# A change to a kernel

A Trainium2 kernel in raw Bass. Each change is traced through the code before it is run; then its result is given, and at the end why.

## The inputs

The reference program's inputs, by name, type and shape:

~~~text
L0_attn_x: float32 [4, 512, 128]
L0_attn_WQ: float32 [128, 128]
L0_attn_WK: float32 [128, 128]
L0_attn_WV: float32 [128, 128]
L0_attn_WO: float32 [128, 128]
L0_ffn_Wr: float32 [128, 8]
L0_ffn_W1: float32 [8, 128, 512]
L0_ffn_b1: float32 [8, 512]
L0_ffn_W2: float32 [8, 512, 128]
L0_ffn_b2: float32 [8, 128]
L1_attn_ln1_g: float32 [128]
L1_attn_ln1_b: float32 [128]
L1_attn_Wq: float32 [128, 1024]
L1_attn_bq: float32 [1024]
L1_attn_Wk: float32 [128, 1024]
L1_attn_bk: float32 [1024]
L1_attn_Wv: float32 [128, 1024]
L1_attn_bv: float32 [1024]
L1_attn_Wg: float32 [128, 1024]
L1_attn_bg: float32 [1024]
L1_attn_decay_logit: float32 [16]
L1_attn_Wo: float32 [1024, 128]
L1_attn_bo: float32 [128]
L1_attn_ln2_g: float32 [128]
L1_attn_ln2_b: float32 [128]
L1_attn_W1: float32 [128, 512]
L1_attn_b1: float32 [512]
L1_attn_W2: float32 [512, 128]
L1_attn_b2: float32 [128]
L1_ffn_w1_w: float32 [512, 128]
L1_ffn_w1_s: float32 [512]
L1_ffn_w2_w: float32 [512, 128]
L1_ffn_w2_s: float32 [512]
L1_ffn_h1_w: float32 [512, 512]
L1_ffn_h1_s: float32 [512]
L1_ffn_h2_w: float32 [512, 512]
L1_ffn_h2_s: float32 [512]
L1_ffn_w3_w: float32 [128, 512]
L1_ffn_w3_s: float32 [128]
~~~

## The kernel

This version passes the check below. Parts that the changes do not touch are left out, as marked.

~~~python
from contextlib import ExitStack
import concourse.bass as bass
from concourse import mybir
ALU = mybir.AluOpType
ACT = mybir.ActivationFunctionType
AXX = mybir.AxisListType.X
F32 = mybir.dt.float32
F32R = mybir.dt.float32r
BF16 = mybir.dt.bfloat16
U32 = mybir.dt.uint32
P = 128
NB = 4
TB = 4
SEQ = TB * P
NT = NB * TB
H = 16
DK = P // H
NG = 4
E = 8
TOPK = 2
CAP = int(NB * SEQ * 1.25 / E)
SLOTS = TOPK * CAP
ST = SLOTS // P
HALF = SLOTS // 2
FF = 4
LF = 8
EPS = 1e-5
DUMP = E * SLOTS
NEG = -1e30
NM = 2 * NG
MXU = (0, 1, 3, 5)
OU = (2, 4, 6, 7)
RSU = 1 + 2 * TB
N_CONST = 4 * P + 16 + 2 * NT + 8 + 3
TURN2_AT = 5
COLS = [("ln1_g", 1), ("ln1_b", 1), ("ln2_g", 1), ("ln2_b", 1), ("bq", LF), ("bk", LF), ("bv", LF), ("bg", LF),
        ("decay_logit", LF), ("b1", FF), ("w1_s", FF), ("w2_s", FF), ("h1_s", FF), ("h2_s", FF), ("eb1", E * FF)]
COL = {}
# ... lines 39 to 42 left out
N_COLS = _at
ROWS = ["bo", "b2", "w3_s"] + [f"eb2_{e}" for e in range(E)]
ROW = {n: i for i, n in enumerate(ROWS)}
def TURN(b):
    return b * 3 + 3 if isinstance(b, int) and b == NB - 1 else b * 3 + 4
def VAR(b):
    return b * 4 + 4 if isinstance(b, int) and b == NB - 1 else b * 4 + 6
def build(nc, d):
    ctx = ExitStack()
    with ctx:
        def sb(name, shape, dt=F32):
            return ctx.enter_context(nc.sbuf_tensor(name, shape, dt))
        def sem(name):
            return ctx.enter_context(nc.semaphore(name))
        ps = ctx.enter_context(nc.psum_tensor("ps", [P, 8, 512], F32))
        X = sb("X", [P, NT, P])
# ... lines 59 to 63 left out
        slot_base = const[:, 4 * P:4 * P + 16]
        dump_row = const[:, 4 * P + 16:4 * P + 16 + 2 * NT]
        iota8 = const[:, 4 * P + 16 + 2 * NT:4 * P + 24 + 2 * NT]
        c0 = 4 * P + 24 + 2 * NT
        q_part, k_part, k_one = const[:, c0:c0 + 1], const[:, c0 + 1:c0 + 2], const[:, c0 + 2:c0 + 3]
        identb = sb("identb", [P, P], BF16)
# ... lines 70 to 73 left out
        mhalf = sb("mhalf", [P, 4])
        decay = sb("decay", [P, LF])
        wq = sb("wq", [P, P])
        wk = sb("wk", [P, P])
        wv = sb("wv", [P, P])
        wo = sb("wo", [P, P])
        WQS = sb("WQS", [P, H, 4, DK])
        WKS = sb("WKS", [P, H, 4, DK])
        xnT = sb("xnT", [P, NB * SEQ])
        V = sb("V", [P, TB * H, 32])
        rq = sb("rq", [P, SEQ], F32R)
        rk = sb("rk", [P, SEQ], F32R)
        QS = sb("QS", [P, 2, SEQ], F32R)
        KS = sb("KS", [P, 2, SEQ], F32R)
        QM = sb("QM", [P, 2, SEQ], F32R)
        mx = sb("mx", [P, TB, 4])
        MX = sb("MX", [P, TB, 4, 32], F32R)
        PT = sb("PT", [P, 4, TB, SEQ])
        rden = sb("rden", [P, TB * 4])
        O = sb("O", [P, TB, P])
        VR = sb("VR", [P, NT, P])
        OG = sb("OG", [P, SEQ])
        OT = sb("OT", [P, SEQ])
        stats = sb("stats", [P, 4, 6])
        mv = sb("mv", [P, 4, 2])
        veps = sb("veps", [P, 4])
        rstd = sb("rstd", [P, 4])
        xn = sb("xn", [P, TB, P])
        wr = sb("wr", [P, E])
        xn2T = sb("xn2T", [P, SEQ])
        lg = sb("lg", [P, TB, E])
        top = sb("top", [P, TB, 8])
# ... lines 106 to 108 left out
        ohb = sb("ohb", [P, 8, 8], BF16)
        seen = sb("seen", [P, TB + 1, 16])
        seenb = sb("seenb", [P, TB, 16], BF16)
        rank = sb("rank", [P, 8, 8])
        sel = sb("sel", [P, 8, 8])
        keep = sb("keep", [P, 8])
        pos = sb("pos", [P, 8])
        pos2 = sb("pos2", [P, 8])
        posS = sb("posS", [P, 8], U32)
        posG = sb("posG", [P, 2 * NT], U32)
        dl = sb("dl", [P, TB])
        ex = sb("ex", [P, TB])
        w1t = sb("w1t", [P, TB])
        wts = sb("wts", [P, 2 * NT])
        zero = sb("zero", [P, 10 * P])
        W1 = sb("W1", [P, 2, FF * P])
        W2 = sb("W2", [P, 2, FF, P])
        XS = sb("XS", [P, 2, ST, P])
        XST = sb("XST", [P, 2, SLOTS])
        HT = sb("HT", [P, 2, FF, SLOTS])
        YS = zero[:, :].rearrange("p (s j n) -> p s j n", s=2, n=P)
        G = HT[:, :, :, :].rearrange("p s f n -> p (s f n)")[:, 0:2 * NT * P].rearrange("p (n c) -> p n c", c=P)
        lw = {n: sb("lw_" + n, [P, LF * P]) for n in ("Wq", "Wk", "Wv", "Wg")}
        lwo = sb("lwo", [P, LF, P])
        lw1 = sb("lw1", [P, FF * P])
        lw2 = sb("lw2", [P, FF, P])
        fw1 = sb("fw1", [P, FF * P])
        fw2 = sb("fw2", [P, FF * P])
        fh1 = sb("fh1", [P, FF, FF * P])
        fh2 = sb("fh2", [P, FF, FF * P])
        fw3 = sb("fw3", [P, FF, P])
        u = VR[:, 0 * TB:1 * TB, :]
        ubo = VR[:, 1 * TB:2 * TB, :]
        r = VR[:, 2 * TB:3 * TB, :]
        rx = VR[:, 3 * TB:4 * TB, :]
        aT = sb("aT", [P, SEQ])
        vs = xnT[:, 0:0 + 2 * SEQ].rearrange("p (a n) -> p a n", a=2)
        gs = xnT[:, 2 * SEQ:2 * SEQ + 2 * SEQ].rearrange("p (a n) -> p a n", a=2)
        Vflat = V[:, :, :].rearrange("p n k -> p (n k)")
        kv = OG[:, :]
        st = Vflat[:, 0:0 + 2 * SEQ].rearrange("p (a n) -> p a n", a=2)
        qg = Vflat[:, 2 * SEQ:2 * SEQ + 2 * SEQ].rearrange("p (a n) -> p a n", a=2)
        xp = O[:, :, :]
        aT2 = xn2T[:, :]
        sl = XST[:, :, 0:SEQ]
        oT = PT[:, 0:2, :, :].rearrange("p i j n -> p (i j) n")
        hA = PT[:, 2, :, :]
        hB = PT[:, 3, :, :]
        yo = sb("yo", [P, TB, P])
        xs_dram = nc.dram_tensor("xs_dram", [DUMP + TOPK * NB * SEQ, P], F32, kind="Internal").ap()
        ys_dram = nc.dram_tensor("ys_dram", [DUMP, P], F32, kind="Internal").ap()
        x_in = [sem(f"x_in{b}") for b in range(NB)]
        par_in = sem("par_in")
        w0_in = sem("w0_in")
        w1_in = sem("w1_in")
        setup = sem("setup")
        bfc = sem("bfc")
        dve0 = sem("dve0")
        var0, rs0, xn0, tp0, tc0, vp0, vc0 = (sem(n) for n in ("var0", "rs0", "xn0", "tp0", "tc0", "vp0", "vc0"))
        l0 = sem("l0")
        lA = sem("lA")
        rs_full, rs_free = sem("rs_full"), sem("rs_free")
        parts = sem("parts")
        mx_done = sem("mx_done")
        m_full, m_done = sem("m_full"), sem("m_done")
        ts_full, exp_done = sem("ts_full"), sem("exp_done")
        pv_done, v_ready = sem("pv_done"), sem("v_ready")
        varA, rsA, xnA = sem("varA"), sem("rsA"), sem("xnA")
        og_done, lT = sem("og_done"), sem("lT")
        e_full, e_done = sem("e_full"), sem("e_done")
        oh_done, dl_done, ex_done, pos_done = sem("oh_done"), sem("dl_done"), sem("ex_done"), sem("pos_done")
        zeroed, scattered = sem("zeroed"), sem("scattered")
        ew_in = [sem(f"ew_in{s}") for s in range(2)]
        xs_in = [sem(f"xs_in{s}") for s in range(2)]
        xt_full, xt_done = sem("xt_full"), sem("xt_done")
        h_full, h_done = sem("h_full"), sem("h_done")
        y_full, y_done = sem("y_full"), sem("y_done")
        ys_out = [sem(f"ys_out{s}") for s in range(2)]
        gathered, rows_here = sem("gathered"), sem("rows_here")
        lC = sem("lC")
        v_paced, g_paced = sem("v_paced"), sem("g_paced")
        varC, rsC, lnC = sem("varC"), sem("rsC"), sem("lnC")
        t_full, t_done = sem("t_full"), sem("t_done")
# ... lines 192 to 199 left out
        y_out, out_done = sem("y_out"), sem("out_done")
        bank = [ps[:, i, :] for i in range(8)]
        tp_bank = bank[7]
        def tiles(ap):
            return ap.rearrange("p (t n) -> p t n", n=P)
        block = ctx.enter_context(nc.Block())
        @block.sync
        def _(sp):
            x_v = d["x"].rearrange("(b t p) n -> b p t n", t=TB, p=P)
            for b in range(NB):
                sp.dma_start(X[:, b * TB:(b + 1) * TB, :], x_v[b]).then_inc(x_in[b], 16)
                if b == 0:
                    sp.dma_start(const[:, :], d["const"]).then_inc(par_in, 16)
                    sp.dma_start(cols[:, :], d["cols"]).then_inc(par_in, 16)
                    for t, n in ((wq, "WQ"), (wk, "WK"), (wv, "WV"), (wo, "WO"), (wr, "Wr")):
                        sp.dma_start(t[:, :], d[n]).then_inc(w0_in, 16)
            for i, n in enumerate(("bo", "b2", "w3_s")):
                sp.dma_start(rows[:, i, :], d[n].partition_broadcast(P)).then_inc(w1_in, 16)
            for e in range(E):
                sp.dma_start(rows[:, 3 + e, :], d["eb2"][e].partition_broadcast(P)).then_inc(w1_in, 16)
            sp.wait_ge(setup, 3)
            zv = xs_dram[0:DUMP, :].rearrange("(p r) n -> p (r n)", p=P)
            for i in range(4):
                sp.dma_start(zv[:, i * 10 * P:(i + 1) * 10 * P], zero[:, :]).then_inc(zeroed, 16)
            for n in ("Wq", "Wk", "Wv", "Wg"):
                sp.dma_start(lw[n][:, :], d[n]).then_inc(w1_in, 16)
            sp.dma_start(lwo[:, :, :], d["Wo"].rearrange("(f p) n -> p f n", p=P)).then_inc(w1_in, 16)
            for t, n in ((lw1, "W1"), (fw1, "w1_w"), (fw2, "w2_w")):
                sp.dma_start(t[:, :], d[n]).then_inc(w1_in, 16)
            for t, n in ((lw2, "W2"), (fh1, "h1_w"), (fh2, "h2_w"), (fw3, "w3_w")):
                sp.dma_start(t[:, :, :], d[n].rearrange("(f p) n -> p f n", p=P)).then_inc(w1_in, 16)
            with sp.Fori(0, E // 2) as it:
                for s in range(2):
                    x = it * 2 + s
                    sp.wait_ge(y_full, x + 1)
                    sp.dma_start(W1[:, s, :], d["eW1"][bass.ts(x, P), :]).then_inc(ew_in[s], 16)
                    sp.dma_start(W2[:, s, :, :], d["eW2"][bass.ts(x, FF * P), :]
                                 .rearrange("(f p) n -> p f n", p=P)).then_inc(ew_in[s], 16)
                    sp.wait_ge(scattered, 16 * TOPK * NT)
                    sp.wait_ge(xt_full, x + 1)
                    sp.dma_start(XS[:, s, :, :], xs_dram[bass.ts(x, SLOTS), :]
                                 .rearrange("(j p) n -> p j n", p=P)).then_inc(xs_in[s], 16)
            with sp.Fori(0, NB) as b:
                sp.wait_ge(y_out, b + 1)
                sp.dma_start(d["out"][bass.ts(b, SEQ), :].rearrange("(t p) n -> p t n", p=P),
                             yo[:, :, :]).then_inc(out_done, 16)
            sp.wait_ge(out_done, 16 * NB)
        @block.gpsimd
        def _(g):
            g.memset(zero[:, :], 0.0).then_inc(setup, 1)
            g.memset(mhalf[:, :], -0.5).then_inc(setup, 1)
            g.memset(V[:, :, :], 0.0).then_inc(setup, 1)
            g.memset(WQS[:, :, 3:4, :], 0.0).then_inc(setup, 1)
            g.memset(WKS[:, :, 3:4, :], 0.0).then_inc(setup, 1)
            g.memset(onesb[:, :], 1.0).then_inc(setup, 1)
            g.memset(seen[:, TB, :], 0.0).then_inc(setup, 1)
            g.wait_ge(w0_in, 80)
            for c in range(3):
                g.tensor_copy(WQS[:, :, c, :], wq[:, :].rearrange("p (h k) -> p h k", k=DK)).then_inc(setup, 1)
                g.tensor_copy(WKS[:, :, c, :], wk[:, :].rearrange("p (h k) -> p h k", k=DK)).then_inc(setup, 1)
            g.wait_ge(setup, 13)
            g.memset(V[:, :, DK:DK + 1], 1.0).then_inc(setup, 1)
            g.wait_ge(setup, 14)
            def rsqrt(seen_sem, done_sem, value):
                g.wait_ge(seen_sem, value)
                g.tensor_tensor(rstd[:, :], veps[:, :], mhalf[:, :], ALU.pow).then_inc(done_sem, 1)
            for b in range(NB):
                rsqrt(var0, rs0, b + 1)
            g.wait_ge(zeroed, 64)
            with g.Fori(0, NB) as b:
                rsqrt(varA, rsA, b + 1)
                g.wait_ge(pos_done, b + 1)
                g.sem_inc(g_paced, 1)
                for t in range(TB):
                    for k in range(TOPK):
                        g.indirect_dma_start(
                            out=xs_dram, out_offset=bass.IndirectOffsetOnAxis(ap=posS[:, 2 * t + k:2 * t + k + 1], axis=0),
                            in_=xn[:, t, :], in_offset=None).then_inc(scattered, 16)
            g.wait_ge(ys_out[0], 16 * E // 2)
            g.wait_ge(ys_out[1], 16 * E // 2)
            def gather(b):
                for i in range(2 * TB):
                    c = b * 2 * TB + i
                    g.indirect_dma_start(
                        out=G[:, c, :], out_offset=None, in_=ys_dram,
                        in_offset=bass.IndirectOffsetOnAxis(ap=posG[:, c:c + 1], axis=0)).then_inc(gathered, 16)
            def gather_end(b):
                g.wait_ge(gathered, 16 * 2 * TB * (b + 1))
                g.sem_inc(rows_here, 1)
            def add_bo(c):
                g.wait_ge(u_in, c + 1)
                g.tensor_tensor(ubo[:, :, :], u[:, :, :],
                                rows[:, ROW["bo"]:ROW["bo"] + 1, :].to_broadcast([P, TB, P]), ALU.add).then_inc(ubo_done, 1)
            def add_b2(c):
                g.wait_ge(rx_in, c + 1)
                g.tensor_tensor(rx[:, :, :], rx[:, :, :],
                                rows[:, ROW["b2"]:ROW["b2"] + 1, :].to_broadcast([P, TB, P]), ALU.add).then_inc(rx_done, 1)
            gather(0)
            gather_end(0)
            rsqrt(varC, rsC, 1)
            rsqrt(varC, rsC, 2)
            add_bo(0)
            gather(1)
            gather_end(1)
            rsqrt(varC, rsC, 3)
            rsqrt(varC, rsC, 4)
            gather(2)
            rsqrt(varC, rsC, 5)
            add_b2(0)
            add_bo(1)
# ... lines 310 to 312 left out
            def layer1(b, attn, prep):
                rsqrt(varC, rsC, VAR(b))
                if attn:
                    rsqrt(varC, rsC, VAR(b) + 1)
                    add_b2(b + 1)
                if prep:
                    rsqrt(varC, rsC, VAR(b) + 2)
                    rsqrt(varC, rsC, VAR(b) + 3)
                    add_bo(b + 2)
            with g.Fori(0, NB - 2) as b:
                layer1(b, True, True)
            layer1(NB - 2, True, False)
            layer1(NB - 1, False, False)
        @block.scalar
        def _(act):
            act.wait_ge(par_in, 32)
            act.activation(identb[:, :], const[:, 0:P], ACT.Copy).then_inc(bfc, 1)
            act.activation(maskb[:, :], const[:, P:2 * P], ACT.Copy).then_inc(bfc, 1)
            act.activation(maskTb[:, :], const[:, 2 * P:3 * P], ACT.Copy).then_inc(bfc, 1)
            act.activation(trib[:, :], tri_f, ACT.Copy).then_inc(bfc, 1)
            act.activation(decay[:, :], cols[:, COL["decay_logit"]:COL["decay_logit"] + LF], ACT.Sigmoid).then_inc(bfc, 1)
            act.wait_ge(setup, 14)
            for b in range(NB):
                act.wait_ge(tp0, b + 1)
                act.activation(xnT[:, b * SEQ:(b + 1) * SEQ], bank[b % 2], ACT.Copy).then_inc(tc0, 1)
                act.wait_ge(vp0, b + 1)
                act.activation(VR[:, b * TB:(b + 1) * TB, :], tiles(bank[2 + b % 2]), ACT.Copy).then_inc(vc0, 1)
            def round_parts(b, g):
                slot = (g * RSU) % 2
                act.wait_ge(rs_full, b * NG * RSU + g * RSU + 1)
                act.activation(rq[:, :], ps[:, 2 * slot, :], ACT.Identity).then_inc(parts, 1)
                act.activation(rk[:, :], ps[:, 2 * slot + 1, :], ACT.Identity, bias=k_one).then_inc(parts, 1)
            def gate_exp(tb):
                act.wait_ge(dl_done, tb + 1)
                act.activation(ex[:, :], dl[:, :], ACT.Exp).then_inc(ex_done, 1)
            def store_sums(b, g):
                act.wait_ge(pv_done, b * 2 * NG + 2 * g + 4)
                act.activation(OG[:, :], bank[6], ACT.Identity).then_inc(og_done, 1)
            def attention(b, tail, following):
                act.activation(V[:, :, 0:DK], VR[:, bass.ts(b, TB), :].rearrange("p t (h k) -> p (t h) k", k=DK),
                               ACT.Identity).then_inc(v_ready, 1)
                for g in range(NG):
                    if g < NG - 1:
                        round_parts(b, g + 1)
                    elif following:
                        round_parts(b + 1, 0)
                    for i in range(4):
                        hh = g * 4 + i
                        if i % 2 == 0:
                            act.wait_ge(pv_done, b * 2 * NG + hh // 2 + 1)
                        for j in range(TB):
                            n = hh * TB + j
                            act.wait_ge(ts_full, b * H * TB + n + 1)
                            act.activation(PT[:, i, j, j * P:SEQ], ps[:, 4 + n % 2, 0:SEQ - j * P], ACT.Exp,
                                           scale=float(DK) ** -0.5).then_inc(exp_done, 1)
                        if g and i == 1:
                            store_sums(b, g - 1)
                    if tail and g == 1:
                        gate_exp(b - 1)
                store_sums(b, NG - 1)
            act.wait_ge(vc0, NB)
            round_parts(0, 0)
            attention(0, False, True)
            with act.Fori(1, NB - 1) as b:
                attention(b, True, True)
            attention(NB - 1, True, False)
            gate_exp(NB - 1)
            with act.Fori(0, E // 2) as it:
                for s in range(2):
                    x = it * 2 + s
                    for f in range(FF):
                        act.wait_ge(h_full, x * FF + f + 1)
                        act.activation(HT[:, s, f, :].rearrange("p (a n) -> p a n", a=2),
                                       ps[:, 2 * (f % 2):2 * (f % 2) + 2, 0:HALF], ACT.Gelu,
                                       bias=cols[:, bass.ds(x * FF + (COL["eb1"] + f), 1)]).then_inc(h_done, 1)
                    act.wait_ge(y_done, x + 2)
                    act.dma_start(ys_dram[bass.ts(x, SLOTS), :].rearrange("(j p) n -> p j n", p=P),
                                  YS[:, s, :, :]).then_inc(ys_out[s], 16)
            def col(name, f=0):
                return cols[:, COL[name] + f:COL[name] + f + 1]
            def turned(n, dst, **kw):
                act.wait_ge(t_full, n)
                act.activation(dst, bank[4], ACT.Identity, **kw).then_inc(t_done, 1)
            def attn_in(n):
                turned(n, aT[:, :], scale=col("ln1_g"), bias=col("ln1_b"))
            def ffn_in(n):
                turned(n, aT2, scale=col("ln2_g"), bias=col("ln2_b"))
            def vg(c, f):
                if f >= 2:
                    act.wait_ge(k_done, c * LF + f - 1)
                    act.wait_ge(q_done, c * LF + f - 1)
                act.wait_ge(qkvg, c * 4 * LF + 4 * f + 1)
                act.activation(vs[:, f % 2, :], bank[0], ACT.Identity, bias=col("bv", f)).then_inc(v_done, 1)
                act.wait_ge(qkvg, c * 4 * LF + 4 * f + 3)
                act.activation(gs[:, f % 2, :], bank[2], ACT.Sigmoid, bias=col("bg", f)).then_inc(g_done, 1)
            def layer1(b, attn, prep):
                def hidden(n, dst, **kw):
                    act.wait_ge(hid_full, b * 12 + n + 1)
                    act.activation(dst, bank[6 + n % 2], ACT.Gelu, **kw).then_inc(hid_done, 1)
# ... lines 412 to 422 left out
                for f in range(FF):
                    act.wait_ge(a_full, b * 2 * FF + 2 * f + 1)
                    if f >= 2:
                        act.wait_ge(a_done, b * FF + f - 1)
                    act.activation(sl[:, f % 2, :], bank[f % 2], ACT.Silu, scale=col("w1_s", f)).then_inc(sl_done, 1)
                for f in range(FF):
                    hidden(4 + f, hB[:, f, :], scale=col("h1_s", f))
# ... lines 430 to 439 left out
            ffn_in(3)
            with act.Fori(0, NB - 2) as b:
                layer1(b, True, True)
            layer1(NB - 2, True, False)
            layer1(NB - 1, False, False)
        @block.vector
        def _(v):
            v.sem_inc(rs_free, 2)
            v.sem_inc(exp_done, 2)
            v.sem_inc(pv_done, 2)
            v.sem_inc(hid_done, 1)
            v.sem_inc(xt_done, 1)
            v.sem_inc(h_done, 2)
            v.sem_inc(y_done, 1)
            v.sem_inc(y_full, 2)
            v.sem_inc(xt_full, 2)
            class Order:
                def __init__(self, s, n, it):
                    self.s, self.n, self.it, self.k = s, n, it, 0
                def __call__(self, ins):
                    self.k += 1
                    ins.then_inc(self.s, 1)
                    v.wait_ge(self.s, self.it * self.n + self.k)
            def ln_stats(src, link, var_s):
                v.sem_inc(v_paced, 1)
                for t in range(TB):
                    ins = v.bn_stats(stats[:, t, :], src(t))
                link(ins)
                v.sem_inc(v_paced, 1)
                for t in range(TB):
                    ins = v.bn_aggr(mv[:, t, :], stats[:, t, :])
                link(ins)
                v.tensor_scalar(veps[:, :], mv[:, :, 1], EPS, None, ALU.add).then_inc(var_s, 1)
            def ln_apply(src, dst, rs_s, value, done):
                v.wait_ge(rs_s, value)
                for t in range(TB):
                    ins = v.tensor_scalar(dst(t), src(t), mv[:, t, 0:1], rstd[:, t:t + 1], ALU.subtract, ALU.mult)
                ins.then_inc(done, 1)
            def layernorm(src, dst, link, var_s, rs_s, value, done):
                ln_stats(src, link, var_s)
                ln_apply(src, dst, rs_s, value, done)
            o0 = Order(l0, 0, 0)
            for b in range(NB):
                v.wait_ge(x_in[b], 16)
                if b:
                    v.wait_ge(tp0, b)
                layernorm(lambda t: X[:, b * TB + t, :], lambda t: xn[:, t, :], o0, var0, rs0, b + 1, xn0)
            v.wait_ge(setup, 14)
            v.wait_ge(par_in, 32)
            v.memset(MX[:, :, :, :].bitcast(F32), 0.0).then_inc(l0, 1)
            v.wait_ge(l0, 2 * NB + 1)
            NLA = 2 * NG
            NLT = 22
            def make_parts(b, g):
                u0 = g * RSU
                slot = u0 % 2
                v.wait_ge(parts, b * 2 * NG + 2 * g + 2)
                v.scalar_tensor_tensor(out=QS[:, g % 2, :], in0=rq[:, :].bitcast(F32), scalar=q_part,
                                       in1=ps[:, 2 * slot, :], op0=ALU.mult, op1=ALU.add)
                v.scalar_tensor_tensor(out=KS[:, g % 2, :], in0=rk[:, :].bitcast(F32), scalar=k_part,
                                       in1=ps[:, 2 * slot + 1, :], op0=ALU.mult, op1=ALU.add).then_inc(rs_free, 1)
            def row_max(b, g, n):
                t, hp = n // 2, n % 2
                use = g * RSU + 1 + n
                slot = use % 2
                v.wait_ge(rs_full, b * NG * RSU + use + 1)
                v.tensor_reduce(mx[:, t, 2 * hp:2 * hp + 2], ps[:, 2 * slot:2 * slot + 2, 0:(t + 1) * P],
                                AXX, ALU.max).then_inc(rs_free, 1)
            def minus_max(b, g, link):
                v.wait_ge(rs_free, b * NG * RSU + (g + 1) * RSU + 2)
                link(v.tensor_scalar(MX[:, :, :, 24], mx[:, :, :], -1.0, None, ALU.mult))
                v.scalar_tensor_tensor(out=MX[:, :, :, 25], in0=mx[:, :, :], scalar=-1.0,
                                       in1=MX[:, :, :, 24].bitcast(F32), op0=ALU.mult,
                                       op1=ALU.subtract).then_inc(mx_done, 1)
            def add_max(b, g):
                v.wait_ge(m_full, b * NM + MXU[g] + 1)
                v.tensor_tensor(QM[:, g % 2, :], QS[:, g % 2, :].bitcast(F32), tp_bank, ALU.add).then_inc(m_done, 1)
            def attention(b, tail, following):
                link = Order(lA, NLA, b)
                def normalise(g):
                    v.wait_ge(m_full, b * NM + OU[g] + 1)
                    o = tp_bank.rearrange("p (t i k) -> p t i k", t=TB, i=4)
                    rd = rden[:, :].rearrange("p (t i) -> p t i", t=TB)
                    link(v.reciprocal(rd, o[:, :, :, DK]))
                    for t in range(TB):
                        ins = v.tensor_tensor(
                            O[:, t, g * 32:(g + 1) * 32].rearrange("p (i k) -> p i k", k=DK), o[:, t, :, 0:DK],
                            rd[:, t, :].rearrange("p (i a) -> p i a", a=1).to_broadcast([P, 4, DK]), ALU.mult)
                    ins.then_inc(m_done, 1)
                for g in range(NG):
                    minus_max(b, g, link)
                    add_max(b, g)
                    unit = (b, g + 1) if g < NG - 1 else (b + 1, 0) if following else None
                    if unit:
                        make_parts(*unit)
                    for n in range(8):
                        if unit:
                            row_max(*unit, n)
                        if n == 5 and g:
                            normalise(g - 1)
                        if tail and (g, n) in TAIL_AT:
                            tail(TAIL_AT[g, n])
                normalise(NG - 1)
                assert link.k == NLA, link.k
            TAIL_AT = {(0, 1): "turn", (0, 5): "stats", (0, 6): "norm", (1, 1): "turn2", (1, 5): "choose", (2, 1): "place"}
            def tail_of(b):
                link = Order(lT, NLT, b)
                def xt(t):
                    return X[:, bass.ds(b * TB + t, 1), :].rearrange("p a n -> p (a n)")
                def piece(name):
                    parts_of[name]()
                def turn():
                    v.wait_ge(e_full, b * 5 + 1)
                    v.tensor_copy(OT[:, :], tp_bank).then_inc(e_done, 1)
                def stats_():
                    v.wait_ge(e_full, b * 5 + 2)
                    xb = X[:, bass.ts(b, TB), :]
                    v.tensor_tensor(xb, tiles(tp_bank), xb, ALU.add).then_inc(e_done, 1)
                    v.wait_ge(e_done, b * 5 + 2)
                    ln_stats(xt, link, varA)
                def norm():
                    v.wait_ge(scattered, b * 16 * TOPK * TB)
                    ln_apply(xt, lambda t: xn[:, t, :], rsA, b + 1, xnA)
                def turn2():
                    v.wait_ge(e_full, b * 5 + 3)
                    v.tensor_copy(xn2T[:, :], tp_bank).then_inc(e_done, 1)
# ... lines 566 to 626 left out
            with v.Fori(0, E // 2) as it:
                for s in range(2):
                    x = it * 2 + s
                    v.wait_ge(xt_full, x + 3)
                    v.tensor_copy(XST[:, s, 0:512], bank[6])
                    v.tensor_copy(XST[:, s, 512:SLOTS], bank[7][:, 0:P]).then_inc(xt_done, 1)
                    v.wait_ge(y_full, x + 3)
                    v.wait_ge(ys_out[s], it * 16)
# ... lines 635 to 637 left out
            def prepare(c, ln, link):
                def tile_x(t):
                    return X[:, bass.ds(c * TB + t, 1), :].rearrange("p a n -> p (a n)")
                def combine():
                    v.wait_ge(rows_here, c + 1)
                    for k in range(2):
                        for t in range(TB):
                            xt = tile_x(t)
                            gt = G[:, bass.ds(c * 2 * TB + (2 * t + k), 1), :].rearrange("p a n -> p (a n)")
                            wt = wts[:, bass.ds(c * 2 * TB + (2 * t + k), 1)]
                            ins = v.scalar_tensor_tensor(out=xt, in0=gt, scalar=wt, in1=xt, op0=ALU.mult, op1=ALU.add)
                        link(ins)
                def stats1():
                    ln_stats(tile_x, link, varC)
                def apply1(first=isinstance(c, int) and c == 0):
                    if not first:
                        v.wait_ge(ubo_done, c)
                    ln_apply(tile_x, lambda t: u[:, t, :], rsC, ln + 1, u_in)
                def stats2():
                    v.wait_ge(u_in, c + 1)
                    ln_stats(lambda t: u[:, t, :], link, varC)
                def apply2():
                    ln_apply(lambda t: u[:, t, :], lambda t: xp[:, t, :], rsC, ln + 2, lnC)
# ... lines 661 to 677 left out
            def residual(c, row, ln, link):
                v.wait_ge(row_full, row)
                v.wait_ge(ubo_done, c + 1)
                v.tensor_tensor(r[:, :, :], tiles(bank[5]), ubo[:, :, :], ALU.add).then_inc(row_done, 1)
                v.wait_ge(row_done, row)
                ln_stats(lambda t: r[:, t, :], link, varC)
                v.tensor_tensor(rx[:, :, :], r[:, :, :], X[:, bass.ts(c, TB), :], ALU.add).then_inc(rx_in, 1)
                ln_apply(lambda t: r[:, t, :], lambda t: xn[:, t, :], rsC, ln + 1, lnC)
            def layer1(b, attn, prep, link):
                xb = X[:, bass.ts(b, TB), :]
                def tile_x(t):
                    return X[:, bass.ds(b * TB + t, 1), :].rearrange("p a n -> p (a n)")
                def second():
                    v.wait_ge(row_full, b * 3 + 2)
                    v.wait_ge(rx_done, b + 1)
                    v.tensor_tensor(xb, tiles(bank[5]), rx[:, :, :], ALU.add).then_inc(row_done, 1)
                    v.wait_ge(row_done, b * 3 + 2)
                    ln_stats(tile_x, link, varC)
                def second_apply():
                    ln_apply(tile_x, lambda t: xn[:, t, :], rsC, VAR(b), lnC)
# ... lines 698 to 707 left out
                for f in range(FF):
                    v.wait_ge(a_full, b * 2 * FF + 2 * f + 2)
                    v.wait_ge(sl_done, b * FF + f + 1)
                    v.scalar_tensor_tensor(out=hA[:, f, :], in0=bank[2 + f % 2],
                                           scalar=cols[:, COL["w2_s"] + f:COL["w2_s"] + f + 1],
                                           in1=sl[:, f % 2, :], op0=ALU.mult, op1=ALU.mult).then_inc(a_done, 1)
                if attn:
                    residual(b + 1, b * 3 + 3, VAR(b), link)
                if prep:
                    for piece in prepare(b + 2, VAR(b) + 1, link):
                        piece()
                v.wait_ge(row_full, b * 3 + (4 if attn else 3))
                v.wait_ge(out_done, b * 16)
                v.tensor_tensor(yo[:, :, :], tiles(bank[5]),
                                rows[:, ROW["w3_s"]:ROW["w3_s"] + 1, :].to_broadcast([P, TB, P]),
                                ALU.mult).then_inc(row_done, 1)
                v.wait_ge(row_done, b * 3 + (4 if attn else 3))
                v.tensor_tensor(yo[:, :, :], yo[:, :, :], xb, ALU.add).then_inc(y_out, 1)
            link = Order(lP, 0, 0)
# ... lines 727 to 729 left out
            for f in range(LF):
                attend(0, f, link)
                if f >= 2 and pieces:
                    pieces.pop(0)()
            residual(0, 1, 4, link)
            NLC = LF + 2 + 2 + 2 + 4
            with v.Fori(0, NB - 2) as b:
                link = Order(lC, NLC, b)
                layer1(b, True, True, link)
                assert link.k == NLC, link.k
            link = Order(lE, 0, 0)
            layer1(NB - 2, True, False, link)
            layer1(NB - 1, False, False, link)
        @block.tensor
        def _(pe):
            pe.wait_ge(par_in, 32)
            pe.wait_ge(w0_in, 80)
            for b in range(NB):
                pe.wait_ge(xn0, b + 1)
                if b >= 2:
                    pe.wait_ge(tc0, b - 1)
                for t in range(TB):
                    mm = pe.transpose(bank[b % 2][:, t * P:(t + 1) * P], xn[:, t, :], ident)
                mm.then_inc(tp0, 1)
                pe.wait_ge(tc0, b + 1)
                if b >= 2:
                    pe.wait_ge(vc0, b - 1)
                for t in range(TB):
                    c = (b * TB + t) * P
                    mm = pe.matmul(bank[2 + b % 2][:, t * P:(t + 1) * P], xnT[:, c:c + P], wv[:, :], start=True, stop=True)
                mm.then_inc(vp0, 1)
            pe.wait_ge(setup, 14)
            pe.wait_ge(bfc, 4)
            pe.wait_ge(vc0, NB)
            def tail_of(b):
                def piece(name):
                    if name == "turn":
                        for t in range(TB):
                            mm = pe.transpose(tp_bank[:, t * P:(t + 1) * P], O[:, t, :], ident)
                    elif name == "wo":
                        pe.wait_ge(e_done, b * 5 + 1)
                        for t in range(TB):
                            mm = pe.matmul(tp_bank[:, t * P:(t + 1) * P], OT[:, t * P:(t + 1) * P], wo[:, :],
                                           start=True, stop=True)
                    elif name == "turn2":
                        pe.wait_ge(xnA, b + 1)
                        for t in range(TB):
                            mm = pe.transpose(tp_bank[:, t * P:(t + 1) * P], xn[:, t, :], ident)
                    elif name == "logits":
                        pe.wait_ge(e_done, b * 5 + 3)
                        for t in range(TB):
                            mm = pe.matmul(tp_bank[:, t * E:(t + 1) * E], xn2T[:, t * P:(t + 1) * P], wr[:, :],
                                           start=True, stop=True)
                    else:
                        pe.wait_ge(oh_done, b + 1)
                        pe.wait_ge(e_done, b * 5 + 4)
                        for t in range(TB):
                            c = slice(t * 16, (t + 1) * 16)
                            pe.matmul(tp_bank[:, c], trib[:, :], ohb[:, 2 * t:2 * t + 2, :].rearrange("p k e -> p (k e)"),
                                      start=True, stop=False)
                            mm = pe.matmul(tp_bank[:, c], onesb[:, :], seenb[:, t, :], start=False, stop=True)
                    mm.then_inc(e_full, 1)
                return piece
            def slot_of(b, use):
                pe.wait_ge(rs_free, b * NG * RSU + use + 1)
                return use % 2
            def project(b, g):
                s = slot_of(b, g * RSU)
                x = xnT[:, bass.ts(b, SEQ)]
                pe.matmul(ps[:, 2 * s, :], WQS[:, 4 * g:4 * g + 4, :, :].rearrange("p h c k -> p (h c k)"), x,
                          start=True, stop=True)
                pe.matmul(ps[:, 2 * s + 1, :], WKS[:, 4 * g:4 * g + 4, :, :].rearrange("p h c k -> p (h c k)"), x,
                          start=True, stop=True).then_inc(rs_full, 1)
            def row_scores(b, g, n):
                t, hp = n // 2, n % 2
                s = slot_of(b, g * RSU + 1 + n)
                if n == 0:
                    pe.wait_ge(rs_free, b * NG * RSU + g * RSU + 3)
                for a in range(2):
                    i = 2 * hp + a
                    pe.matmul(ps[:, 2 * s + a, 0:(t + 1) * P], QS[32 * i:32 * i + 32, g % 2, t * P:(t + 1) * P],
                              KS[32 * i:32 * i + 32, g % 2, 0:(t + 1) * P], start=True, stop=False)
                    mm = pe.matmul(ps[:, 2 * s + a, t * P:(t + 1) * P], identb[:, :], maskb[:, :],
                                   start=False, stop=True)
                mm.then_inc(rs_full, 1)
            def attention(b, tail, following):
                def claim(m, e):
                    pe.wait_ge(m_done, b * NM + m)
                    if tail:
                        pe.wait_ge(e_done, (b - 1) * 5 + e)
                def turn_max(g):
                    claim(MXU[g], (0, 2, 4, 5)[g])
                    pe.wait_ge(mx_done, b * NG + g + 1)
                    for t in range(TB):
                        mm = pe.transpose(tp_bank[:, t * P:(t + 1) * P],
                                          MX[:, t, :, :].rearrange("p i c -> p (i c)").bitcast(F32), ident)
                    mm.then_inc(m_full, 1)
                def key_scores(g, i, js):
                    for j in js:
                        n = (g * 4 + i) * TB + j
                        pe.wait_ge(exp_done, b * H * TB + n + 1)
                        pe.matmul(ps[:, 4 + n % 2, 0:SEQ - j * P], KS[32 * i:32 * i + 32, g % 2, j * P:(j + 1) * P],
                                  QM[32 * i:32 * i + 32, g % 2, j * P:SEQ], start=True, stop=False)
                        pe.matmul(ps[:, 4 + n % 2, 0:P], identb[:, :], maskTb[:, :],
                                  start=False, stop=True).then_inc(ts_full, 1)
                def values(g, p, js):
                    if 0 in js:
                        pe.wait_ge(exp_done, b * H * TB + (4 * g + 2 * p + 2) * TB + 2)
                        if p == 0:
                            pe.wait_ge(v_ready, b + 1)
                            pe.wait_ge(og_done, b * NG + g)
                    for j in js:
                        for i in (2 * p, 2 * p + 1):
                            mm = pe.matmul(bank[6][32 * i:32 * i + 32, j * P:SEQ], V[:, j * H + g * 4 + i, :],
                                           PT[:, i, j, j * P:SEQ], start=(j == 0), stop=(j == TB - 1),
                                           skip_group_check=True)
                    if TB - 1 in js:
                        mm.then_inc(pv_done, 1)
                def turn_out(g):
                    claim(OU[g], (3, 5, 5, 5)[g])
                    pe.wait_ge(og_done, b * NG + g + 1)
                    for t in range(TB):
                        mm = pe.transpose(tp_bank[:, t * P:(t + 1) * P], OG[:, t * P:(t + 1) * P], ident)
                    mm.then_inc(m_full, 1)
                def piece(m, e, name):
                    if tail:
                        claim(m, e)
                        tail(name)
                for g in range(NG):
                    unit = (b, g + 1) if g < NG - 1 else (b + 1, 0) if following else None
                    if unit:
                        project(*unit)
                    turn_max(g)
                    pe.wait_ge(m_done, b * NM + MXU[g] + 1)
                    for i in range(4):
                        before = (g, 0) if i >= 2 else (g - 1, 1) if g else None
                        if i == 1 and g < 3:
                            piece((1, 2, 4)[g], (0, 2, 4)[g], ("turn", "turn2", "ranks")[g])
                        if i == 3:
# ... lines 869 to 876 left out
                        if before:
                            values(*before, (0,) if i % 2 == 0 else (1, 2, 3))
                values(NG - 1, 1, range(TB))
                turn_out(NG - 1)
            project(0, 0)
            for n in range(8):
                row_scores(0, 0, n)
            attention(0, None, True)
            with pe.Fori(1, NB - 1) as b:
                attention(b, tail_of(b - 1), True)
# ... lines 887 to 918 left out
            def turn(n, src):
                pe.wait_ge(lnC, n)
                pe.wait_ge(t_done, n - 1)
                for t in range(TB):
                    mm = pe.transpose(bank[4][:, t * P:(t + 1) * P], src[:, t, :], ident)
                mm.then_inc(t_full, 1)
            def to_rows(row, src, w, n):
                pe.wait_ge(row_done, row - 1)
                for t in range(TB):
                    for f in range(n):
                        mm = pe.matmul(bank[5][:, t * P:(t + 1) * P], src[:, f, t * P:(t + 1) * P], w[:, f, :],
                                       start=(f == 0), stop=(f == n - 1))
                mm.then_inc(row_full, 1)
            def project1(c, f):
                for m, (n, done) in enumerate((("Wv", v_done), ("Wk", k_done), ("Wg", g_done), ("Wq", q_done))):
                    pe.wait_ge(done, c * LF + f)
                    pe.matmul(bank[m], lw[n][:, f * P:(f + 1) * P], aT[:, :], start=True, stop=True).then_inc(qkvg, 1)
            def layer1(b, attn, prep):
                def hidden(n, products):
                    pe.wait_ge(hid_done, b * 12 + n)
                    for i, (w, x) in enumerate(products):
                        mm = pe.matmul(bank[6 + n % 2], w, x, start=(i == 0), stop=(i == len(products) - 1))
                    mm.then_inc(hid_full, 1)
# ... lines 942 to 1004 left out
    at = 4 * P
# ... lines 1006 to 1020 left out
def kernel(**inputs):
# ... lines 1022 to 1044 left out
    d = {k[3:]: nc.dram_tensor(k, v.shape, mybir.dt.from_np(v.dtype), kind="ExternalInput").ap() for k, v in arrays.items()}
    d["out"] = nc.dram_tensor("out_dram", (NT * P, P), F32, kind="ExternalOutput").ap()
# ... lines 1047 to 1050 left out
~~~

## The check

Each version is built for the chip and then run in the instruction-level simulator with its race detector on. The run must end, and the outputs must be finite and agree with the reference within bounds. A version can fail by a data race, a semaphore race, a deadlock, NaN or inf, wrong values, a read of memory that it has not written, or a refusal by the build. The simulator fills memory that was never written with NaN and refuses most reads of bytes that still belong to an earlier tile.

## Change 1, to the kernel above

~~~diff
--- before.py
+++ after.py
@@ -86,6 +86,7 @@
         QS = sb("QS", [P, 2, SEQ], F32R)
         KS = sb("KS", [P, 2, SEQ], F32R)
         QM = sb("QM", [P, 2, SEQ], F32R)
+        KP = sb("KP", [P, 2, 4, SEQ], F32R)
         mx = sb("mx", [P, TB, 4])
         MX = sb("MX", [P, TB, 4, 32], F32R)
         PT = sb("PT", [P, 4, TB, SEQ])
@@ -121,13 +122,16 @@
         w1t = sb("w1t", [P, TB])
         wts = sb("wts", [P, 2 * NT])
         zero = sb("zero", [P, 10 * P])
-        W1 = sb("W1", [P, 2, FF * P])
-        W2 = sb("W2", [P, 2, FF, P])
-        XS = sb("XS", [P, 2, ST, P])
-        XST = sb("XST", [P, 2, SLOTS])
+        PTflat = PT[:, :, :, :].rearrange("p i j n -> p (i j n)")
+        _w, _x = 2 * FF * P, 2 * SLOTS
+        W1 = PTflat[:, 0:_w].rearrange("p (s n) -> p s n", s=2)
+        W2 = PTflat[:, _w:2 * _w].rearrange("p (s f n) -> p s f n", s=2, f=FF)
+        XS = PTflat[:, 2 * _w:2 * _w + _x].rearrange("p (s j n) -> p s j n", s=2, j=ST)
+        XST = PTflat[:, 2 * _w + _x:2 * _w + 2 * _x].rearrange("p (s n) -> p s n", s=2)
         HT = sb("HT", [P, 2, FF, SLOTS])
+        HTflat = HT[:, :, :, :].rearrange("p s f n -> p (s f n)")
         YS = zero[:, :].rearrange("p (s j n) -> p s j n", s=2, n=P)
-        G = HT[:, :, :, :].rearrange("p s f n -> p (s f n)")[:, 0:2 * NT * P].rearrange("p (n c) -> p n c", c=P)
+        G = HTflat[:, 0:2 * NT * P].rearrange("p (n c) -> p n c", c=P)
         lw = {n: sb("lw_" + n, [P, LF * P]) for n in ("Wq", "Wk", "Wv", "Wg")}
         lwo = sb("lwo", [P, LF, P])
         lw1 = sb("lw1", [P, FF * P])
@@ -150,7 +154,7 @@
         qg = Vflat[:, 2 * SEQ:2 * SEQ + 2 * SEQ].rearrange("p (a n) -> p a n", a=2)
         xp = O[:, :, :]
         aT2 = xn2T[:, :]
-        sl = XST[:, :, 0:SEQ]
+        sl = HTflat[:, 2 * NT * P:2 * NT * P + 2 * SEQ].rearrange("p (a n) -> p a n", a=2)
         oT = PT[:, 0:2, :, :].rearrange("p i j n -> p (i j) n")
         hA = PT[:, 2, :, :]
         hB = PT[:, 3, :, :]
@@ -169,6 +173,7 @@
         lA = sem("lA")
         rs_full, rs_free = sem("rs_full"), sem("rs_free")
         parts = sem("parts")
+        padded = sem("padded")
         mx_done = sem("mx_done")
         m_full, m_done = sem("m_full"), sem("m_done")
         ts_full, exp_done = sem("ts_full"), sem("exp_done")
@@ -231,6 +236,7 @@
             with sp.Fori(0, E // 2) as it:
                 for s in range(2):
                     x = it * 2 + s
+                    sp.wait_ge(pv_done, NB * 2 * NG + 2)
                     sp.wait_ge(y_full, x + 1)
                     sp.dma_start(W1[:, s, :], d["eW1"][bass.ts(x, P), :]).then_inc(ew_in[s], 16)
                     sp.dma_start(W2[:, s, :, :], d["eW2"][bass.ts(x, FF * P), :]
@@ -259,22 +265,52 @@
                 g.tensor_copy(WKS[:, :, c, :], wk[:, :].rearrange("p (h k) -> p h k", k=DK)).then_inc(setup, 1)
             g.wait_ge(setup, 13)
             g.memset(V[:, :, DK:DK + 1], 1.0).then_inc(setup, 1)
-            g.wait_ge(setup, 14)
+            for i in range(8):
+                ins = g.tensor_copy(KP[:, i // 4, i % 4, :], zero[:, 0:SEQ])
+            ins.then_inc(setup, 1)
+            g.wait_ge(setup, 15)
             def rsqrt(seen_sem, done_sem, value):
                 g.wait_ge(seen_sem, value)
                 g.tensor_tensor(rstd[:, :], veps[:, :], mhalf[:, :], ALU.pow).then_inc(done_sem, 1)
             for b in range(NB):
                 rsqrt(var0, rs0, b + 1)
-            g.wait_ge(zeroed, 64)
-            with g.Fori(0, NB) as b:
-                rsqrt(varA, rsA, b + 1)
+            def pad(b, grp):
+                g.wait_ge(rs_free, b * NG * RSU + grp * RSU + 3)
+                if not (isinstance(b, int) and b == 0 and grp == 0):
+                    g.wait_ge(ts_full, b * H * TB + (grp - 1) * 4 * TB)
+                g.sem_inc(g_paced, 1)
+                for i in range(4):
+                    q = slice(32 * i, 32 * i + 32)
+                    ins = g.tensor_copy(KP[q, grp % 2, i, :], KS[q, grp % 2, :])
+                ins.then_inc(padded, 1)
+            def scatter(b, pads):
                 g.wait_ge(pos_done, b + 1)
+                g.wait_ge(padded, pads)
                 g.sem_inc(g_paced, 1)
                 for t in range(TB):
                     for k in range(TOPK):
                         g.indirect_dma_start(
                             out=xs_dram, out_offset=bass.IndirectOffsetOnAxis(ap=posS[:, 2 * t + k:2 * t + k + 1], axis=0),
                             in_=xn[:, t, :], in_offset=None).then_inc(scattered, 16)
+            def attention(b, tail, following):
+                pad(b, 1)
+                if tail:
+                    rsqrt(varA, rsA, b)
+                pad(b, 2)
+                pad(b, 3)
+                if tail:
+                    scatter(b - 1, b * NG + NG)
+                    g.wait_ge(scattered, b * 16 * TOPK * TB)
+                if following:
+                    pad(b + 1, 0)
+            pad(0, 0)
+            attention(0, False, True)
+            g.wait_ge(zeroed, 64)
+            with g.Fori(1, NB - 1) as b:
+                attention(b, True, True)
+            attention(NB - 1, True, False)
+            rsqrt(varA, rsA, NB)
+            scatter(NB - 1, NB * NG)
             g.wait_ge(ys_out[0], 16 * E // 2)
             g.wait_ge(ys_out[1], 16 * E // 2)
             def gather(b):
@@ -331,7 +367,7 @@
             act.activation(maskTb[:, :], const[:, 2 * P:3 * P], ACT.Copy).then_inc(bfc, 1)
             act.activation(trib[:, :], tri_f, ACT.Copy).then_inc(bfc, 1)
             act.activation(decay[:, :], cols[:, COL["decay_logit"]:COL["decay_logit"] + LF], ACT.Sigmoid).then_inc(bfc, 1)
-            act.wait_ge(setup, 14)
+            act.wait_ge(setup, 15)
             for b in range(NB):
                 act.wait_ge(tp0, b + 1)
                 act.activation(xnT[:, b * SEQ:(b + 1) * SEQ], bank[b % 2], ACT.Copy).then_inc(tc0, 1)
@@ -484,7 +520,7 @@
                 if b:
                     v.wait_ge(tp0, b)
                 layernorm(lambda t: X[:, b * TB + t, :], lambda t: xn[:, t, :], o0, var0, rs0, b + 1, xn0)
-            v.wait_ge(setup, 14)
+            v.wait_ge(setup, 15)
             v.wait_ge(par_in, 32)
             v.memset(MX[:, :, :, :].bitcast(F32), 0.0).then_inc(l0, 1)
             v.wait_ge(l0, 2 * NB + 1)
@@ -758,7 +794,7 @@
                     c = (b * TB + t) * P
                     mm = pe.matmul(bank[2 + b % 2][:, t * P:(t + 1) * P], xnT[:, c:c + P], wv[:, :], start=True, stop=True)
                 mm.then_inc(vp0, 1)
-            pe.wait_ge(setup, 14)
+            pe.wait_ge(setup, 15)
             pe.wait_ge(bfc, 4)
             pe.wait_ge(vc0, NB)
             def tail_of(b):
@@ -805,10 +841,16 @@
                 s = slot_of(b, g * RSU + 1 + n)
                 if n == 0:
                     pe.wait_ge(rs_free, b * NG * RSU + g * RSU + 3)
+                if n == 2:
+                    pe.wait_ge(padded, b * NG + g + 1)
                 for a in range(2):
                     i = 2 * hp + a
-                    pe.matmul(ps[:, 2 * s + a, 0:(t + 1) * P], QS[32 * i:32 * i + 32, g % 2, t * P:(t + 1) * P],
-                              KS[32 * i:32 * i + 32, g % 2, 0:(t + 1) * P], start=True, stop=False)
+                    if n < 2:
+                        pe.matmul(ps[:, 2 * s + a, 0:(t + 1) * P], QS[32 * i:32 * i + 32, g % 2, t * P:(t + 1) * P],
+                                  KS[32 * i:32 * i + 32, g % 2, 0:(t + 1) * P], start=True, stop=False)
+                    else:
+                        pe.matmul(ps[:, 2 * s + a, 0:(t + 1) * P], QS[:, g % 2, t * P:(t + 1) * P],
+                                  KP[:, g % 2, i, 0:(t + 1) * P], start=True, stop=False)
                     mm = pe.matmul(ps[:, 2 * s + a, t * P:(t + 1) * P], identb[:, :], maskb[:, :],
                                    start=False, stop=True)
                 mm.then_inc(rs_full, 1)
@@ -828,8 +870,8 @@
                     for j in js:
                         n = (g * 4 + i) * TB + j
                         pe.wait_ge(exp_done, b * H * TB + n + 1)
-                        pe.matmul(ps[:, 4 + n % 2, 0:SEQ - j * P], KS[32 * i:32 * i + 32, g % 2, j * P:(j + 1) * P],
-                                  QM[32 * i:32 * i + 32, g % 2, j * P:SEQ], start=True, stop=False)
+                        pe.matmul(ps[:, 4 + n % 2, 0:SEQ - j * P], KP[:, g % 2, i, j * P:(j + 1) * P],
+                                  QM[:, g % 2, j * P:SEQ], start=True, stop=False)
                         pe.matmul(ps[:, 4 + n % 2, 0:P], identb[:, :], maskTb[:, :],
                                   start=False, stop=True).then_inc(ts_full, 1)
                 def values(g, p, js):
~~~

### Trace

1. Hunks, in order.
 - KP added: `[P, 2, 4, SEQ]` F32R.
 - W1, W2, XS and XST become views of PT. HTflat is named, and G is unchanged in place.
 - sl moves to HTflat 4096 onward.
 - Semaphore `padded` added.
 - SP expert loop waits `pv_done` at `NB * 2 * NG + 2`.
 - Pool zeroes KP (setup becomes 15). pad, scatter and attention replace the old varA loop, and the `zeroed` wait moves.
 - ACT, Vector and PE wait setup 15.
 - row_scores waits `padded` at n == 2 and uses KP for n >= 2. key_scores uses KP and the full QM.

2. Space. KP adds 2*4*512*4 = 16384 bytes per partition. The removed buffers held 4096 + 4096 + 5120 + 5120 = 18432. The total shrinks by 2048, so there is no new pressure.

3. View ranges. CAP = 320, SLOTS = 640, ST = 5, `_w` = 1024, `_x` = 1280. W1 is 0..1024, W2 ..2048, XS ..3328, XST ..4608, and PT has 8192. In HT, 5120 elements exist; G takes 0..4096 and sl 4096..5120, which is exactly 2*SEQ. Each rearrange divides evenly: 1280 = 2*5*128. Nothing runs out of bounds.

4. Setup count. Seven memsets, six copies and the V memset give 14; the last KP copy gives 15. `g.wait_ge(setup, 13)` precedes the copies from `zero`, so its memset has landed. Only the eighth copy increments. Each Q7 core takes Pool instructions in order and that increment needs all eight cores, so 15 covers all eight copies. YS later overwrites `zero`, but Vector has already waited 15. SP only reads `zero`. Closed.

5. Does the full-height product give the same value? KP[:, s, i] is zero except in rows 32i..32i+31, where pad copies KS. QS rows 0..127 are all written by make_parts, and QM rows by `v.tensor_tensor(QM[:, g % 2, :], ...)` over all partitions. MX was memset before columns 24 and 25 are filled, so the zeros multiply finite numbers. Later pads touch only the diagonal block of the same slot, so the zeros survive. The Pool copy has SBUF operands only, same partitions in and out, starting at 0/32/64/96. The matmul operands are both F32R, K = 128 and N <= 512. Legal and equal.

6. Is KS ready at each pad? rs_free starts at 2. make_parts(0,0) makes it 3, and pad(0,0) waits 0+0+3. For (1,2): 36+18+3 = 57. Before it come 2 + 36 + 18 = 56, and make_parts(1,2) makes 57. For (3,3): 108+27+3 = 138, again its own make_parts. Only Vector increments this semaphore, so the value names one instruction.

7. Can pad overwrite KP still being read? The slot's previous user is unit grp-2. ts_full after group g of block b is b*64 + (g+1)*16. pad(0,2) waits 16 (group 0 complete), pad(0,3) waits 32, pad(1,0) waits 48 (groups 0 to 2), and pad(1,1) waits 64. pad(0,1) waits 0, but slot 1 had no reader. For row_scores of unit grp-2: they precede that unit's key_scores on PE, whose matmuls complete in program order. Closed.

8. Can Vector overwrite KS while pad reads it? make_parts of unit g+1 follows add_max(b,g), which waits m_full from turn_max(g). Before turn_max(g), PE has passed `pe.wait_ge(padded, b * NG + g)` for unit g-1 inside row_scores(b,g-1,2). The pad of unit g-1 is therefore complete before Vector reuses its slot. For g = 0 the same slot belongs to block b-1's unit 3, whose padded wait lies still earlier. The chain holds.

9. padded counts. Order (0,0), (0,1), ... gives 4b+g+1, matching the PE wait. key_scores of a unit follow its row_scores in the printed structure, so they need no wait of their own. The precise interleaving inside attention is partly left out. `scatter(b - 1, b * NG + NG)` follows pad(b,3), value 4b+4; the last call waits 16, the total.

10. Deadlock, trip b = 1. Pool does pad(1,1), which needs make_parts(1,1), issued by Vector before its row_max calls, and ts_full 64, from the preceding block. PE then passes row_scores(1,1,2). Vector reaches stats at (0,5), and varA becomes 1. Pool's rsqrt waits 1, so norm at (0,6) gets rsA 1. pad(1,2) needs Vector's group 1 and PE's group 0. pad(1,3) needs make_parts(1,3), issued at the start of Vector's group 2, and ts_full 96, groups 0 and 1. Place at (2,1) may block Vector on PE's ranks, but pad(1,3) does not need place, so PE is not held.
 Next scatter(0) waits pos_done 1, then scattered 128 = 8*16. After that pad(2,0) needs make_parts(2,0) in Vector's group 3 and ts_full 112, PE's groups 0 to 2. PE's group 3 waits for it only at n == 2. No cycle.

11. First and last trips. Pool's four LN rsqrts precede pad(0,0), so vc0 and the first round_parts are reachable. In the last block: pad(3,1), rsqrt 3, pad(3,2), pad(3,3), scatter(2), scattered 384, then rsqrt 4 and scatter(3). norm of tail b waits only b*128, already issued. `g.wait_ge(zeroed, 64)` still precedes the first scatter, and the SP zeroing DMAs need only setup 3. Closed.

12. Does the expert prefetch race with PT? pv_done gets 2 initially and 8 per block: 2 + 32 = 34, the waited value. Every increment is needed, so all values matmuls have read PT, after ACT's exps. XS loads and XST evacuations come behind that wait on SP, the latter through xs_in and PE. SP's prior work is independent of this wait, and attention waits on no expert load.

13. Later reuse. oT covers 0..4095, and hA starts at 4096, overlapping XST's end. These are written after the expert phase: gathers wait both ys_out sums, and prepare waits rows_here, by which time PE has consumed W1, W2, XS and XST. attend is partly left out, but its inputs come from later PE products. sl lies in HT's slot 1, f = 2 and 3. ACT writes it after a_full, so PE's last HT read is complete, and gathers into G end at 4096. No live overlap is found.

14. Remaining waits. rstd is rewritten only after varA from Vector, which has passed its earlier ln_apply. Scatter reads xn after pos_done. Extra g_paced increments meet no printed wait. One semaphore more has no visible cost, though the total is not counted here.

15. Weighing. No fault was found. The riskiest new access is the Pool write of KP against PE's reads of the same slot, closed by `g.wait_ge(ts_full, b * H * TB + (grp - 1) * 4 * TB)`. The PT overlay comes next, closed by `sp.wait_ge(pv_done, NB * 2 * NG + 2)`. Left-out interleaving keeps some doubt. The forecast is that the version passes.

Verdict before the run: it passes the check (chance of passing: 86 in 100).

### Result

The version passed the check.

## Why change 1 passed

A near version failed with a data race:

~~~text
RaceCondition: Serialization hazard (Pool instruction with Q7 core 2 reading SBUF partitions 32-47 then Pool instruction with Q7 core 0 reading SBUF partitions 32-47): the earlier instruction completes at semaphore $142 >= 128 and engine Pool has only waited for $142 >= 0 when the current instruction issues; two Q7 cores both reading, or both writing, the same 16 SBUF partitions at the same time can corrupt data and hang the Pool engine (seen on trn2 hardware). Make the Pool engine wait for the earlier instruction's completion before it issues the current one.
Earlier instruction:
[cut]
~~~

From that version to this one:

~~~diff
--- before.py
+++ after.py
@@ -301,4 +301,5 @@
                 if tail:
                     scatter(b - 1, b * NG + NG)
+                    g.wait_ge(scattered, b * 16 * TOPK * TB)
                 if following:
                     pad(b + 1, 0)
~~~

The easiest place to break is Pool's move from `scatter(b - 1, ...)` to `pad(b + 1, 0)`. The scatter's eight indirect DMAs span all partitions. The pad copies start at partitions 0, 32, 64 and 96. Q7 cores are counted from an operand's start partition, so core 0 of the copy with `q = slice(32, 64)` reads partitions 32-47, which core 2 reads in an instruction starting at 0.

The message states the deciding rule: two cores must not both read the same 16 partitions at once. The Trainium skill's GPSIMD reference says only that consecutive Pool instructions are no barrier between cores, and warns of stale reads.

The near version lacked `g.wait_ge(scattered, b * 16 * TOPK * TB)`. Its message has the earlier instruction completing at 128 = 16*2*4, the eighth DMA of block 0, with Pool having waited only for 0. The likely pair is that DMA and the copy at partition 32 in `pad(2, 0)`; the message is cut before naming them. The added line waits 128 at b = 1 and 256 at b = 2.

Other neighbours are ordered too: `rsqrt(varA, rsA, b)` before `pad(b, 2)` through `rsA`, Vector and `rs_free`; pads before scatter through `padded`. In the printed lines of the passing kernel only the copies in `pad` have operands that start at partition 32, 64 or 96; every other Pool compute operand starts at partition 0. A chip was not run.

The trace in hindsight. The forecast was right, but the real risk was never examined. Steps 6 to 9 decided it, by ordering the KS and KP accesses; step 10 recorded "scattered 128 = 8*16" only as a link in the deadlock check. No step asked which Q7 core reads which partitions when copies start at 32, 64 or 96, and step 15 named KP reuse as the riskiest access. Steps 9, 10 and 13 leaned partly on left-out lines of `attention`, `place` and `attend`; the pass settles their doubts for the simulator.

To carry over. When Pool instructions starting at partition 32, 64 or 96 are added next to Pool instructions or indirect DMAs starting at 0, and both read, or both write, some of the same 16 partitions, check that a wait, directly or through another engine, or an explicit drain puts Pool behind the earlier one's completion, even if both only read and touch different tensors.
